# A change to a kernel

A Trainium2 kernel in raw Bass. Each change is traced through the code before it is run; then its result is given, and at the end why.

## The inputs

From the reference program:

~~~python
kernel_name = 'mk_sandwich_d1_jaxref_r8_8b87e7'
~~~

The reference program's inputs, by name, type and shape:

~~~text
L0_attn_hidden_states: float32 [2, 512, 512]
L0_attn_Wq_a: float32 [512, 192]
L0_attn_q_a_ln_w: float32 [192]
L0_attn_Wq_b: float32 [192, 6144]
L0_attn_Wkv_a: float32 [512, 128]
L0_attn_kv_a_ln_w: float32 [64]
L0_attn_Wkv_b: float32 [64, 8192]
L0_attn_Wo: float32 [4096, 512]
L0_ffn_w1q: float32 [1376, 128]
L0_ffn_a1: float32 [2, 512]
L0_ffn_b1: float32 [1376, 2]
L0_ffn_w3q: float32 [1376, 128]
L0_ffn_a3: float32 [2, 512]
L0_ffn_b3: float32 [1376, 2]
L0_ffn_w2q: float32 [512, 344]
L0_ffn_a2: float32 [2, 1376]
L0_ffn_b2: float32 [512, 2]
~~~

## The kernel

This version passes the check below. Parts that the changes do not touch are left out, as marked.

~~~python
import concourse.bass as bass
from concourse import mybir
import numpy as np
F32 = mybir.dt.float32
F32R = mybir.dt.float32r
ALU = mybir.AluOpType
ACT = mybir.ActivationFunctionType
AX = mybir.AxisListType
P = 128
BATCH, SEQ, D = 2, 512, 512
TOK = BATCH * SEQ
TB = TOK // P
QB = SEQ // P
DC = D // P
H, PAIRS = 32, 16
RQ, RKV = 192, 64
NOPE, ROPE, VD = 128, 64, 128
HR = ROPE // 2
LAT = RQ + RKV + ROPE
SCALE = float(NOPE + ROPE) ** -0.5
LN_EPS, RMS_EPS = 1e-5, 1e-6
BIG = 3.0e38
XB = 5
GATE, UP = (5, 6, 0), (7, 2, 1)
YB = (4, 5, 6)
TQ = (XB, 4)
UNITS = 2 * QB
PU = BATCH * UNITS
HID, RANK = 1376, 2
FOLD = 4
W2C = HID // FOLD
RT = (W2C + P - 1) // P
RROWS = [min(P, W2C - P * r) for r in range(RT)]
SQ_COLS = 2 * 2 * P + 2 * RKV + 2 * 2 * ROPE
SV_COLS = 2 * RKV + 2 * D
LORA_SCALE = 0.5
CST_BYTES = 4 * (3 * SEQ + 8)
# ... lines 38 to 40 left out
    def __init__(self, nc, start, end):
        self.nc, self.at, self.end = nc, start, end
    def take(self, name, shape, dt=F32):
        t = self.nc.alloc_sbuf_tensor_at(name, shape, dt, offset=self.at)
        self.at += (4 * int(np.prod(shape[1:])) + 31) // 32 * 32
        assert self.at <= self.end, (name, self.at, self.end)
        return t
def build(nc, x_d, wa_d, lnw_d, cst_d, kcs_d, sq_d, sv_d, w13_d, bs_d, a13_d, a2_d, w2_d, b2_d, out_d):
    wvo_d = nc.dram_tensor("wvo_scratch", [PAIRS, P, D], F32, kind="Internal").ap()
    top = nc.sbuf_usable_end // 32 * 32
    start = (nc.sbuf_base + 63) // 64 * 64
    keep = Map(nc, start, top)
    ident = keep.take("ident", [P, P])
# ... lines 54 to 62 left out
    att = Map(nc, late, top)
    ql_hi = att.take("ql_hi", [P, 2, TOK], F32R)
    ql_lo = att.take("ql_lo", [P, 2, TOK], F32R)
    sq = att.take("sq", [P, SQ_COLS])
# ... lines 67 to 72 left out
    sv = att.take("sv", [P, SV_COLS])
    qt_hi = att.take("qt_hi", [P, BATCH, 2, SEQ], F32R)
    qt_lo = att.take("qt_lo", [P, BATCH, 2, SEQ], F32R)
    small = att.take("small", [P, 64])
    qrot = att.take("qrot", [P, 2, SEQ])
    qswp = att.take("qswp", [P, 2, SEQ])
    ss = att.take("ss", [P, 2, SEQ])
    pr = att.take("pr", [P, 4, SEQ])
    rb = att.take("rb", [P, QB, 2, RKV])
    rsb = att.take("rsb", [P, SEQ])
    vs = att.take("vs", [P, D])
    att.at += 32
    pt = att.take("pt", [P, 2, 2, QB, SEQ])
    negmax = small[:, 0:8]
    rsum = small[:, 8:24]
    rinv = small[:, 24:32]
# ... lines 89 to 145 left out
    bank = [nc.alloc_psum_tensor(f"bank{i}", [P, 512], F32) for i in range(8)]
    def slot(q):
        return (15, 14, 13, 12, 11, 10, 5, 4, 3, 2, 9, 8, 7, 6, 1, 0)[q]
    def product(t):
        return t % 2 if t else 6
    def sems(phase, words):
        return Semaphores((n, nc.alloc_semaphore(f"{phase}_{n}")) for n in words.split())
    f = sems("first", """eps_set table_set stats_made_raw ident_zero ident_made wa_in lnw_in cst_in kcs_in stats_made std_made rstd_made xn_made
        x_turned xt_hi_made xt_split wa_hi_made wa_split lat_made squares_summed std_rms_made rstd_rms_made
        qn_made krot_parts kvn_made qk_turned qk_hi_made qk_split""")
    x_in = [nc.alloc_semaphore(f"x_in{t}") for t in range(TB)]
    a = sems("attention", """s_seen rinv_seen sq_in sv_in wq_made wq_hi_made wq_split q_made q_rotated pe_added qt_hi_made qt_split
        s_made s_masked exp_made p_turned p_moved o_made rinv_made rb_made r_made r_moved o_scaled
        wvo_made wvo_moved wvo_out""")
    c = sems("projection", """xn2_made wv_in0 wv_in1 wv_in2 wv_copied wv_hi_made wv_split o_hi_made o_split o_used x1_in w13_in bs_in a13_in
        dve_step std1_made z_made std2_made fold_made dots_raw dots_made lt_zero y_turned xt2_moved lp_hi_made lp_split""")
# ... lines 162 to 168 left out
    with block:
        @block.sync
        def _(sp):
# ... lines 172 to 176 left out
            sp.dma_start(kcs[:, :, :, :], kcs_d).then_inc(f.kcs_in, 16)
            sp.dma_start(sq[:, :], sq_d[0]).then_inc(a.sq_in, 16)
            for t in range(4, TB):
                sp.dma_start(xa[:, t, :], xb[t]).then_inc(x_in[t], 16)
            sp.dma_start(cst[:, :], cst_d).then_inc(f.cst_in, 16)
            sp.dma_start(sv[:, :], sv_d[0]).then_inc(a.sv_in, 16)
            with nc.sync.Fori(0, PAIRS - 1) as p:
                sp.wait_ge(a.wq_split, p + 1)
                sp.dma_start(sq[:, :], sq_d[bass.ds(p + 1, 1)].rearrange("a p n -> p (a n)")).then_inc(a.sq_in, 16)
                sp.wait_ge(a.wvo_made, p + 1)
                sp.dma_start(sv[:, :], sv_d[bass.ds(p + 1, 1)].rearrange("a p n -> p (a n)")).then_inc(a.sv_in, 16)
                sp.wait_ge(a.wvo_moved, p + 1)
                sp.dma_start(wvo_d[bass.ds(p, 1)].rearrange("a p n -> p (a n)"), vs[:, :]).then_inc(a.wvo_out, 16)
            sp.wait_ge(a.q_made, 4 * PAIRS)
            for k in range(PAIRS // 2):
                if k == 4:
                    sp.wait_ge(a.wvo_moved, PAIRS)
                    sp.dma_start(wvo_d[PAIRS - 1], vs[:, :]).then_inc(a.wvo_out, 16)
                if k >= 3:
                    sp.wait_ge(c.wv_split, 2 * (k - 2))
                if k == PAIRS // 2 - 1:
                    sp.wait_ge(a.wvo_out, 16 * PAIRS)
                sp.dma_start(wv_raw[:, k % 3, :, :], wvo_d[2 * k:2 * k + 2].rearrange("a p n -> p a n"))\
                  .then_inc((c.wv_in0, c.wv_in1, c.wv_in2)[k % 3], 16)
            sp.wait_ge(a.o_scaled, 2 * PAIRS)
            sp.dma_start(x1[:, :, :], xb.rearrange("t p d -> p t d")).then_inc(c.x1_in, 16)
            sp.wait_ge(c.wv_split, PAIRS)
# ... lines 204 to 217 left out
        def _(pool):
            nc.gpsimd.memset(ident[:, :], 0.0).then_inc(f.ident_zero, 1)
            pool.wait_ge(f.ident_zero, 1)
            nc.gpsimd.affine_select(out=ident[:, :], in_=ident[:, :], compare_op=ALU.not_equal, fill=1.0,
                                    base=0, pattern=[[-1, P]], channel_multiplier=1).then_inc(f.ident_made, 1)
            for k in range(DC):
                pool.wait_ge(f.wa_hi_made, k + 1)
                nc.gpsimd.tensor_tensor(wa_lo[:, k, :], wa[:, k, :], wa_hi[:, k, :].bitcast(F32), ALU.subtract)\
                  .then_inc(f.wa_split, 1)
            def add_rotated(gi, h, spread_before=None):
                if spread_before is not None:
                    pool.wait_ge(a.rb_made, spread_before)
                pool.wait_ge(a.q_rotated, gi + 1)
                nc.gpsimd.tensor_tensor(qrot[RKV:P, h, :], qrot[RKV:P, h, :], qswp[RKV:P, h, :], ALU.add)\
                  .then_inc(a.pe_added, 1)
            def spread(m, added, first=False):
                pool.wait_ge(a.pe_added, added)
                pool.wait_ge(a.rinv_made, m + 1)
                if not first:
                    pool.wait_ge(a.r_made, m)
                pool.sem_inc(a.rinv_seen, 1)
                nc.gpsimd.tensor_copy(rb[:, :, :, :],
                                      rinv.rearrange("p (h i) -> p i h", h=2).unsqueeze(3).to_broadcast([P, QB, 2, RKV]))\
                  .then_inc(a.rb_made, 1)
            def body(p, first=False, last=False):
                for h in range(2):
                    add_rotated(4 * p + 2 + h, h, 2 * p if h == 0 and not first else None)
                spread(2 * p, 4 * p + 4, first)
                if not last:
                    for h in range(2):
                        add_rotated(4 * p + 4 + h, h, 2 * p + 1 if h == 0 else None)
                spread(2 * p + 1, 4 * p + (4 if last else 6))
            for h in range(2):
                add_rotated(h, h)
            body(0, first=True)
            with nc.gpsimd.Fori(1, PAIRS - 1) as p:
                body(p)
            body(PAIRS - 1, last=True)
            for hf in range(2):
                for r in range(RT):
                    n = RROWS[r]
                    for k in range(1, FOLD):
                        pool.wait_ge(g.gu_made, 12 * hf + 4 * r + k + 1)
                        if (hf, r, k) != (0, 0, 1):
                            pool.wait_ge(g.fold_added, 3 * (3 * hf + r) + k - 1)
# ... lines 263 to 266 left out
        def _(act):
            def lat_view(t):
                return bank[2 + t % 2]
# ... lines 270 to 279 left out
            def query_hi(gi, b, h, s_done=None):
                act.wait_ge(a.pe_added, gi + 1)
                if s_done is not None:
                    act.wait_ge(a.s_made, s_done)
                nc.scalar.activation(qt_hi[:, b, h, :], qrot[:, h, :], ACT.Copy).then_inc(a.qt_hi_made, 1)
            def exponent(U, k, s_first=False, old=None):
                n = P * (k % QB + 1)
                act.wait_ge(a.s_masked, U + 1)
                if not s_first:
                    act.wait_ge(a.p_turned, U - 3)
                if old is not None:
                    act.wait_ge(a.rinv_made, old)
                nc.scalar.activation(pr[:, k % 4, 0:n], ss[:, k % 2, 0:n], ACT.Exp, bias=negmax[:, k % 8:k % 8 + 1],
                                     scale=-1.0, accum_out=rsum[:, k:k + 1]).then_inc(a.exp_made, 1)
            def move_p(U, k, old=None):
                i, h, b = k % QB, k // QB % 2, k // UNITS
                act.wait_ge(a.p_turned, U + 1)
                if old is not None:
                    act.wait_ge(a.o_made, old)
                nc.scalar.activation(pt[:, b, h, 0:i + 1, i * P:(i + 1) * P],
                                     bank[2 + k % 2][:, 0:(i + 1) * P].rearrange("p (j q) -> p j q", q=P),
                                     ACT.Copy).then_inc(a.p_moved, 1)
            def move_r(m, first=False):
                act.wait_ge(a.r_made, m + 1)
                if not first:
                    act.wait_ge(a.o_scaled, m)
                nc.scalar.activation(rsb[:, :], bank[XB][:, :], ACT.Copy).then_inc(a.r_moved, 1)
            def split_weights(q):
                act.wait_ge((c.wv_in0, c.wv_in1, c.wv_in2)[q // 2 % 3], 16 * (q // 6 + 1))
                nc.scalar.activation(wv[:, slot(q), 0, :], wv_raw[:, q // 2 % 3, q % 2, :], ACT.Copy)\
                  .then_inc(c.wv_hi_made, 1)
            def split_output(t, hh):
                if t:
                    act.wait_ge(c.o_used, 2 * t + hh - 1)
                if hh:
                    act.wait_ge(a.o_scaled, 2 * PAIRS - (1 if t < QB else 0))
                nc.scalar.activation(o_s[:, hh, 0, :, :], ot[:, t, 8 * hh:8 * hh + 8, :], ACT.Copy)\
                  .then_inc(c.o_hi_made, 1)
            def lora_hi(u):
                act.wait_ge(c.y_turned, u + 1)
                nc.scalar.activation(lg[0:96, u * P:(u + 1) * P], bank[4][0:96, 0:P], ACT.Copy,
                                     scale=cst[0:96, 3 * SEQ:3 * SEQ + 1])
                nc.scalar.activation(lu[0:96, u * P:(u + 1) * P], bank[4][0:96, 0:P], ACT.Copy,
                                     scale=cst[0:96, 3 * SEQ + 1:3 * SEQ + 2]).then_inc(c.lp_hi_made, 1)
            def second_deviation(u):
                act.wait_ge(c.dve_step, 9 * u + 7)
                nc.scalar.activation(st2[:, 8:9], st2[:, 7:8], ACT.Sqrt, bias=eps_ln).then_inc(c.std2_made, 1)
            def normalise_sum(u):
                act.wait_ge(c.dve_step, 9 * u + 9)
                if u:
                    act.wait_ge(c.dots_made, u)
                nc.scalar.activation(xn2[:, :], x1[:, u, :], ACT.Identity, scale=st2[:, 11:12],
                                     bias=st2[:, 12:13]).then_inc(c.xn2_made, 1)
            def move_turned(u):
                act.wait_ge(c.y_turned, u + 1)
                nc.scalar.activation(xft[:, u * P:(u + 1) * P], bank[4][:, P:2 * P], ACT.Copy).then_inc(c.xt2_moved, 1)
            def body(p, first=False, last=False):
                for k in range(PU):
                    if last and k == 6:
                        split_output(0, 0)
                    if last and k in (13, 14):
                        if k == 13:
                            act.wait_ge(a.o_made, 2 * PAIRS - 1)
                        split_weights(k - 7)
                    move_p(PU * p + k, k, 2 * p - 1 + k // UNITS if k % UNITS == 0 and not first else None)
                    n = k + 2
                    if n < PU:
                        exponent(PU * p + n, n, first and n < 4, 2 * p if n == UNITS and not first else None)
                    elif not last:
                        exponent(PU * p + n, n - PU, False, 2 * p + 1 if n == PU else None)
                    if k == (3 if first else 1) and not last:
                        weights_hi(p + 1)
                    if k in (2, 4):
                        h = (k - 2) // 2
                        query_hi(4 * p + 2 + h, 1, h, None if first else PU * (p - 1) + UNITS + QB * (h + 1))
                    if k in (10, 12) and not last:
                        h = (k - 10) // 2
                        query_hi(4 * p + 4 + h, 0, h, PU * p + QB * (h + 1))
                    if k == 5 and not first:
                        move_r(2 * p - 1)
                    if k == 12:
                        move_r(2 * p, first)
                    if k == 9:
                        act.wait_ge(a.wvo_made, p + 1)
                        if not first:
                            act.wait_ge(a.wvo_out, 16 * p)
                        nc.scalar.activation(vs[:, :], bank[XB][:, :], ACT.Copy).then_inc(a.wvo_moved, 1)
            act.wait_ge(f.eps_set, 1)
            nc.scalar.activation(eps[:, 2:3], eps_ln, ACT.Sqrt).then_inc(f.table_set, 1)
            def deviation(t):
                act.wait_ge(f.stats_made, t + 1)
                nc.scalar.activation(st1[:, t, 8:9], st1[:, t, 7:8], ACT.Sqrt, bias=eps_ln).then_inc(f.std_made, 1)
# ... lines 372 to 456 left out
            def down_hi(hf, r):
                n = RROWS[r]
                act.wait_ge(g.fold_added, 3 * (3 * hf + r + 1))
                nc.scalar.activation(fs_hi[0:n, hf, r, :], fs[0:n, hf, r, :], ACT.Copy).then_inc(g.fs_hi_made, 1)
            def lora_down_hi(hf):
                act.wait_ge(g.la_made, RT * (hf + 1))
                nc.scalar.activation(l2[:, hf, :], bank[3][:, :], ACT.Copy, scale=LORA_SCALE).then_inc(g.l2_hi_made, 1)
# ... lines 464 to 504 left out
        def _(dve):
            def weights_lo(w):
                dve.wait_ge(a.wq_hi_made, w + 1)
                pv = bank[XB][:, 0:4 * RKV].rearrange("p (k h n) -> p k h n", k=2, h=2)
                rv = sq[:, SQ_COLS - 4 * ROPE:SQ_COLS].rearrange("p (k h n) -> p k h n", k=2, h=2)
                for cols, src in ((slice(0, RKV), pv), (slice(RKV, P), rv)):
                    nc.vector.tensor_tensor(w1_lo[:, :, cols], src[:, 0], w1_hi[:, :, cols].bitcast(F32), ALU.subtract)
                    last = nc.vector.tensor_tensor(w2[64:P, :, cols], src[64:P, 1], w2[64:P, :, cols].bitcast(F32),
                                                   ALU.subtract)
                last.then_inc(a.wq_split, 1)
            def rotate_swapped(gi, h, first=False):
                dve.wait_ge(a.q_made, gi + 1)
                if not first:
                    dve.wait_ge(a.pe_added, gi - 1)
                G = bank[6 + h]
                nc.vector.tensor_tensor(qswp[64:96, h, :], G[96:128, :], sin1[96:128, :], ALU.mult)
                nc.vector.tensor_tensor(qswp[96:128, h, :], G[64:96, :], sin1[64:96, :], ALU.mult)
            def rotate_own(gi, h, first=False):
                if not first:
                    dve.wait_ge(a.qt_split, gi - 1)
                nc.vector.tensor_tensor(qrot[:, h, :], bank[6 + h][:, :], cos1, ALU.mult).then_inc(a.q_rotated, 1)
            def query_lo(gi, b, h):
                dve.wait_ge(a.qt_hi_made, gi + 1)
                nc.vector.tensor_tensor(qt_lo[:, b, h, :], qrot[:, h, :], qt_hi[:, b, h, :].bitcast(F32), ALU.subtract)\
                  .then_inc(a.qt_split, 1)
            def mask_and_max(U, k, first=False):
                n = P * (k % QB + 1)
                dve.wait_ge(a.s_made, U + 1)
                if not first:
                    dve.wait_ge(a.exp_made, U - 1)
                dve.sem_inc(a.s_seen, 1)
                nc.vector.tensor_tensor_reduce(out=ss[:, k % 2, 0:n], in0=bank[k % 2][:, 0:n], in1=mask[:, SEQ - n:SEQ],
                                               scale=-SCALE, scalar=3.4e38, op0=ALU.add, op1=ALU.min,
                                               accum_out=negmax[:, k % 8:k % 8 + 1]).then_inc(a.s_masked, 1)
            def invert(m, b, first=False):
                dve.wait_ge(a.exp_made, UNITS * (m + 1))
                if not first:
                    dve.wait_ge(a.rb_made, m)
                nc.vector.reciprocal(rinv, rsum[:, UNITS * b:UNITS * (b + 1)]).then_inc(a.rinv_made, 1)
            def scale_o(m, p, b):
                dve.wait_ge(a.r_moved, m + 1)
                dve.wait_ge(a.o_made, m + 1)
                nc.vector.tensor_tensor(ot[:, b * QB:(b + 1) * QB, bass.ds(p, 1), :].rearrange("p t a n -> p t (a n)"),
                                        bank[4][:, :].rearrange("p (t n) -> p t n", t=QB),
                                        rsb[:, :].rearrange("p (t n) -> p t n", t=QB), ALU.mult).then_inc(a.o_scaled, 1)
            def split_weights(q):
                raw = wv_raw[:, q // 2 % 3, q % 2, :]
                if q < 6:
                    dve.wait_ge((c.wv_in0, c.wv_in1, c.wv_in2)[q // 2], 16)
                    nc.vector.tensor_copy(wv[:, slot(q), 0, :], raw).then_inc(c.wv_copied, 1)
                    dve.wait_ge(c.wv_copied, q + 1)
                else:
                    dve.wait_ge(c.wv_hi_made, q - 5)
                nc.vector.tensor_tensor(wv[:, slot(q), 1, :], raw, wv[:, slot(q), 0, :].bitcast(F32), ALU.subtract)\
                  .then_inc(c.wv_split, 1)
            def split_output(t, hh):
                dve.wait_ge(c.o_hi_made, 2 * t + hh + 1)
                nc.vector.tensor_tensor(o_s[:, hh, 1, :, :], ot[:, t, 8 * hh:8 * hh + 8, :],
                                        o_s[:, hh, 0, :, :].bitcast(F32), ALU.subtract).then_inc(c.o_split, 1)
            def lora_lo(u):
                dve.wait_ge(c.lp_hi_made, u + 1)
                for k, l in enumerate((lg, lu)):
                    last = nc.vector.scalar_tensor_tensor(l[64:96, u * P:(u + 1) * P], bank[4][64:96, 0:P],
                                                          cst[64:96, 3 * SEQ + k:3 * SEQ + k + 1],
                                                          l[64:96, u * P:(u + 1) * P].bitcast(F32),
                                                          ALU.mult, ALU.subtract)
                last.then_inc(c.lp_split, 1)
            def body(p, first=False, last=False):
                for k in range(PU):
                    n = k + 2
                    if n < PU or not last:
                        mask_and_max(PU * p + n, n % PU)
                    if last and k == 7:
                        split_output(0, 0)
                    if last and k >= 8:
                        split_weights(k - 8)
                    if k == (4 if first else 2) and not last:
                        weights_lo(p + 1)
                    b, r, gi = (1, k, 4 * p + 2) if k < UNITS else (0, k - UNITS, 4 * p + 4)
                    if k < UNITS or not last:
                        if first and k in (1, 2):
                            rotate_swapped(gi + k - 1, k - 1)
                            if k == 1:
                                rotate_own(gi, 0)
                        elif first and k == 3:
                            rotate_own(gi + 1, 1)
                        elif r == 1:
                            rotate_swapped(gi + 1, 1)
                        elif r in (0, 2) and not (first and k == 0):
                            rotate_own(gi + r // 2, r // 2)
                        if r in (3, 5):
                            query_lo(gi + r // 2 - 1, b, r // 2 - 1)
                        if r == 7 and not last:
                            rotate_swapped(gi + 2, 0)
                    if k == 6 and not first:
                        scale_o(2 * p - 1, p - 1, 1)
                    if k == 13:
                        scale_o(2 * p, p, 0)
                    if k == 7:
                        invert(2 * p, 0, first)
                    if k == 15:
                        invert(2 * p + 1, 1)
            nc.vector.memset(eps_ln, LN_EPS)
            nc.vector.memset(eps_rms, RMS_EPS).then_inc(f.eps_set, 1)
            def moments(t):
                dve.wait_ge(x_in[t], 16)
                nc.vector.bn_stats(st1[:, t, 0:6], xa[:, t, :]).then_inc(f.stats_made_raw, 1)
                dve.wait_ge(f.stats_made_raw, t + 1)
                nc.vector.bn_aggr(st1[:, t, 6:8], st1[:, t, 0:6]).then_inc(f.stats_made, 1)
            def normalise(t):
                dve.wait_ge(f.std_made, t + 1)
                nc.vector.reciprocal(st1[:, t, 9:10], st1[:, t, 8:9]).then_inc(f.rstd_made, 1)
                dve.wait_ge(f.rstd_made, t + 1)
                nc.vector.tensor_scalar(xn[:, t, :], xa[:, t, :], st1[:, t, 6:7], st1[:, t, 9:10],
                                        ALU.subtract, ALU.mult).then_inc(f.xn_made, 1)
            moments(0)
            for t in range(TB + 4):
# ... lines 622 to 667 left out
                if t in (TB, TB + 1):
                    rotate_swapped(t - TB, t - TB, first=True)
                    rotate_own(t - TB, t - TB, first=True)
                if t in (TB + 1, TB + 3):
                    h = (t - TB - 1) // 2
                    query_lo(h, 0, h)
                if t in (TB + 2, TB + 3):
                    mask_and_max(t - TB - 2, t - TB - 2, first=True)
            body(0, first=True)
# ... lines 677 to 679 left out
            split_weights(8)
            split_weights(9)
            split_output(0, 1)
            scale_o(2 * PAIRS - 1, PAIRS - 1, 1)
            steps = [0]
            def step(ins, sem):
                steps[0] += 1
                ins.then_inc(sem, 1)
                dve.wait_ge(sem, steps[0])
            def statistics(st, src, sem):
                step(nc.vector.bn_stats(st[:, 0:6], src), sem)
                step(nc.vector.bn_aggr(st[:, 6:8], st[:, 0:6]), sem)
            def second_scale(u):
                dve.wait_ge(c.std2_made, u + 1)
                step(nc.vector.reciprocal(st2[:, 11:12], st2[:, 8:9]), c.dve_step)
                step(nc.vector.tensor_scalar(st2[:, 12:13], st2[:, 6:7], st2[:, 11:12], -1.0, ALU.mult, ALU.mult),
                     c.dve_step)
            def fold_sum(u):
                dve.wait_ge(c.xn2_made, u + 1)
                if u >= 2:
                    dve.wait_ge(c.y_turned, u - 1)
                nc.vector.tensor_reduce(fold[:, u % 2, :], xn2[:, :].rearrange("p (c n) -> p n c", c=DC), AX.X, ALU.add)\
                  .then_inc(c.fold_made, 1)
# ... lines 703 to 717 left out
            def split_gate(n):
                r, k = n // FOLD, n % FOLD
                cols = slice(k * W2C + r * P, k * W2C + r * P + RROWS[r])
                dve.wait_ge(g.w_hi_made, 2)
                nc.vector.tensor_tensor(w13_lo[:, :, cols], w13[:, :, cols], w13_hi[:, :, cols].bitcast(F32),
                                        ALU.subtract).then_inc(g.w_split, 1)
            for q in range(10, PAIRS):
                split_weights(q)
            split_output(1, 0)
            nc.vector.memset(lt[:, :, :], 0.0).then_inc(c.lt_zero, 1)
            for t in range(TB + 1):
# ... lines 729 to 765 left out
            def down_lo(hf, r):
                n = RROWS[r]
                dve.wait_ge(g.fs_hi_made, 3 * hf + r + 1)
                nc.vector.tensor_tensor(fs_lo[0:n, hf, r, :], fs[0:n, hf, r, :], fs_hi[0:n, hf, r, :].bitcast(F32),
                                        ALU.subtract).then_inc(g.fs_split, 1)
            def lora_down_lo(hf):
                dve.wait_ge(g.l2_hi_made, hf + 1)
                nc.vector.scalar_tensor_tensor(l2[:, hf, :], bank[3][:, :], cst[:, 3 * SEQ + 2:3 * SEQ + 3],
                                               l2[:, hf, :].bitcast(F32), ALU.mult, ALU.subtract).then_inc(g.l2_split, 1)
# ... lines 775 to 842 left out
        def _(pe):
            def three(out, w_hi, w_lo, x_hi, x_lo, start, stop):
                nc.tensor.matmul(out, w_hi, x_hi, start=start, stop=False)
                nc.tensor.matmul(out, w_hi, x_lo, start=False, stop=False)
                return nc.tensor.matmul(out, w_lo, x_hi, start=False, stop=stop)
            def absorb_query(w):
                pe.wait_ge(a.sq_in, 16 * (w + 1))
                for k in range(2):
                    for h in range(2):
                        last = nc.tensor.matmul(bank[XB][:, (2 * k + h) * RKV:(2 * k + h + 1) * RKV],
                                                sq[:, (2 * h + k) * P:(2 * h + k + 1) * P],
                                                sq[:, 4 * P + h * RKV:4 * P + (h + 1) * RKV], start=True, stop=True)
                last.then_inc(a.wq_made, 1)
            def query(gi, b, h, w=None, first=False):
                if w is not None:
                    pe.wait_ge(a.wq_split, w + 1)
                if not first:
                    pe.wait_ge(a.q_rotated, gi - 1)
                out, tok = bank[6 + h][:, :], slice(b * SEQ, (b + 1) * SEQ)
                three(out, w1_hi[:, h, :], w1_lo[:, h, :], ql_hi[:, 0, tok], ql_lo[:, 0, tok], True, False)
                nc.tensor.matmul(out, w2[:, h, :], ql_hi[:, 1, tok], start=False, stop=False)
                nc.tensor.matmul(out, w2[:, h, :], ql_lo[:, 1, tok], start=False, stop=True).then_inc(a.q_made, 1)
            def scores(U, k, gi, first=False):
                i, h, b = k % QB, k // QB % 2, k // UNITS
                if i == 0:
                    pe.wait_ge(a.qt_split, gi + 1)
                if not first:
                    pe.wait_ge(a.s_masked, U - 1)
                keys = slice(b * SEQ, b * SEQ + (i + 1) * P)
                three(bank[k % 2][:, 0:(i + 1) * P], qt_hi[:, b, h, i * P:(i + 1) * P], qt_lo[:, b, h, i * P:(i + 1) * P],
                      kt_hi[:, keys], kt_lo[:, keys], True, True).then_inc(a.s_made, 1)
            def turn_p(U, k, first=False):
                pe.wait_ge(a.exp_made, U + 1)
                if not first:
                    pe.wait_ge(a.p_moved, U - 1)
                for j in range(k % QB + 1):
                    last = nc.tensor.transpose(bank[2 + k % 2][:, j * P:(j + 1) * P], pr[:, k % 4, j * P:(j + 1) * P],
                                               ident[:, :])
                last.then_inc(a.p_turned, 1)
            def output(m, b, js, first=False):
                if 0 in js:
                    pe.wait_ge(a.p_moved, UNITS * (m + 1))
                    if not first:
                        pe.wait_ge(a.o_scaled, m)
                for j in js:
                    for h in range(2):
                        last = nc.tensor.matmul(bank[4][RKV * h:RKV * (h + 1), j * P:SEQ], kvn[:, QB * b + j, 0:RKV],
                                                pt[:, b, h, j, j * P:SEQ], start=(j == 0), stop=(j == QB - 1),
                                                skip_group_check=True)
                if QB - 1 in js:
                    last.then_inc(a.o_made, 1)
            def turn_r(m):
                pe.wait_ge(a.rb_made, m + 1)
                for i in range(QB):
                    last = nc.tensor.transpose(bank[XB][:, i * P:(i + 1) * P], rb[:, i, :, :].rearrange("p h n -> p (h n)"),
                                               ident[:, :])
                last.then_inc(a.r_made, 1)
            def absorb_output(p):
                pe.wait_ge(a.sv_in, 16 * (p + 1))
                for h in range(2):
                    last = nc.tensor.matmul(bank[XB][RKV * h:RKV * (h + 1), :], sv[:, h * RKV:(h + 1) * RKV],
                                            sv[:, 2 * RKV + h * D:2 * RKV + (h + 1) * D], start=True, stop=True)
                last.then_inc(a.wvo_made, 1)
            def project(t, hh, ks=range(PAIRS // 2)):
                pe.wait_ge(c.o_split, 2 * t + hh + 1)
                if t >= 2 and hh == 0:
                    pe.wait_ge(c.z_made, t - 1)
                for k in ks:
                    q = 8 * hh + k
                    if t == 0:
                        pe.wait_ge(c.wv_split, q + 1)
                    last = three(bank[product(t)][:, :], o_s[:, hh, 0, k, :], o_s[:, hh, 1, k, :],
                                 wv[:, slot(q), 0, :], wv[:, slot(q), 1, :], q == 0, q == PAIRS - 1)
                if PAIRS // 2 - 1 in ks:
                    last.then_inc(c.o_used, 1)
            def body(p, first=False, last=False):
                for k in range(PU):
                    n = k + 2
                    if n < PU:
                        scores(PU * p + n, n, 4 * p + n // QB)
                    elif not last:
                        scores(PU * p + n, n - PU, 4 * p + 4)
                    if k == (2 if first else 0) and not last:
                        if first:
                            pe.wait_ge(f.qk_split, TB - 1)
                        else:
                            pe.wait_ge(a.r_moved, 2 * p - 1)
                        absorb_query(p + 1)
                    if k == 1 and not first:
                        output(2 * p - 1, 1, [0])
                    if k == 2 and not first:
                        output(2 * p - 1, 1, [1])
                    if k == 3 and not first:
                        output(2 * p - 1, 1, [2, 3])
                    if k == 4 and not first:
                        if last:
                            pe.wait_ge(a.r_moved, 2 * p - 1)
                        else:
                            pe.wait_ge(a.wq_split, p + 2)
                        turn_r(2 * p - 1)
                    if k == 8:
                        if first:
                            pe.wait_ge(a.wq_split, p + 2)
                        else:
                            pe.wait_ge(a.r_moved, 2 * p)
                        absorb_output(p)
                    if k in (5, 7) and not last:
                        query(4 * p + 4 + k // 7, 0, k // 7, p + 1)
                    if k == 9:
                        output(2 * p, 0, [0], first)
                    if k == 10:
                        output(2 * p, 0, [1, 2, 3])
                    if last and k in (11, 12, 13, 14, 15):
                        project(0, 0, {11: (0,), 12: (1,), 13: (2,), 14: (3, 4), 15: (5,)}[k])
                    if k == 11:
                        pe.wait_ge(a.wvo_moved, p + 1)
                        turn_r(2 * p)
                    if k in (13, 15) and not last:
                        query(4 * p + 6 + k // 15, 1, k // 15)
                    turn_p(PU * p + k, k, first and k < 2)
                    if first and k < 2:
                        if k == 0:
                            pe.wait_ge(f.qk_split, TB)
                        query(2 + k, 1, k)
# ... lines 967 to 1013 left out
            def turn_y(u):
                pe.wait_ge(c.fold_made, u + 1)
                pe.wait_ge(c.dots_made, u + 1)
                if u:
                    pe.wait_ge(c.xt2_moved, u)
                    pe.wait_ge(c.lp_split, u)
                nc.tensor.transpose(bank[4][:, P:2 * P], fold[:, u % 2, :], ident[:, :])
                nc.tensor.transpose(bank[4][0:96, 0:P], lt[:, u % 2, :], ident[:, :]).then_inc(c.y_turned, 1)
            pe.wait_ge(a.r_moved, 2 * PAIRS - 1)
            turn_r(2 * PAIRS - 1)
            pe.wait_ge(a.s_masked, PU * PAIRS)
            project(0, 0, (6, 7))
            project(0, 1)
# ... lines 1027 to 1032 left out
            def gate_or_up(which, G, n, hf):
                r, k = n // FOLD, n % FOLD
                rows, j, tok = RROWS[r], k * W2C + r * P, slice(hf * SEQ, (hf + 1) * SEQ)
                out = bank[(GATE, UP)[which][G % 3]][0:rows, :]
                three(out, w13_hi[:, which, j:j + rows], w13_lo[:, which, j:j + rows], xf_hi[:, tok], xf_lo[:, tok],
                      True, False)
                return nc.tensor.matmul(out, bs_s[:, j:j + rows], (lg, lu)[which][0:96, tok], start=False, stop=True)
# ... lines 1040 to 1053 left out
            for hf in range(2):
                for n in range(12):
                    G = 12 * hf + n
# ... lines 1057 to 1095 left out
def kernel(**inputs):
    import concourse.bacc as bacc
    from concourse.bass_utils import run_bass_kernel_spmd
    I = {k.removeprefix("L0_"): np.asarray(v) for k, v in inputs.items()}
# ... lines 1100 to 1102 left out
    def put(shape, *parts):
        a = np.zeros(shape, f32)
        for at, v in parts:
            a[at] = v
        return a
# ... lines 1108 to 1133 left out
    sq = np.concatenate([qT.reshape(PAIRS, P, -1), kT.reshape(PAIRS, P, -1), pe[:, :P].reshape(PAIRS, P, -1),
                         np.concatenate([pe[:, P:], pe[:, P:]], 1).reshape(PAIRS, P, -1)], 2)
    vT = wkv[:, :, NOPE:].transpose(1, 2, 0).reshape(PAIRS, 2, VD, RKV).transpose(0, 2, 1, 3)
    wo = I["attn_Wo"].reshape(PAIRS, 2, VD, D).transpose(0, 2, 1, 3)
    sv = np.concatenate([vT.reshape(PAIRS, P, -1), wo.reshape(PAIRS, P, -1)], 2)
# ... lines 1139 to 1152 left out
    args = [nc.dram_tensor(k, v.shape, F32, kind="ExternalInput").ap() for k, v in arrays.items()]
    out = nc.dram_tensor("out", x.shape, F32, kind="ExternalOutput").ap()
# ... lines 1155 to 1158 left out
~~~

## The check

Each version is built for the chip and then run in the instruction-level simulator with its race detector on. The run must end, and the outputs must be finite and agree with the reference within bounds. A version can fail by a data race, a semaphore race, a deadlock, NaN or inf, wrong values, a read of memory that it has not written, or a refusal by the build. The simulator fills memory that was never written with NaN and refuses most reads of bytes that still belong to an earlier tile.

## Change 1, to the kernel above

~~~diff
--- before.py
+++ after.py
@@ -46,6 +46,7 @@
         assert self.at <= self.end, (name, self.at, self.end)
         return t
 def build(nc, x_d, wa_d, lnw_d, cst_d, kcs_d, sq_d, sv_d, w13_d, bs_d, a13_d, a2_d, w2_d, b2_d, out_d):
+    rinv_d = nc.dram_tensor("rinv_scratch", [2, QB, P], F32, kind="Internal").ap()
     wvo_d = nc.dram_tensor("wvo_scratch", [PAIRS, P, D], F32, kind="Internal").ap()
     top = nc.sbuf_usable_end // 32 * 32
     start = (nc.sbuf_base + 63) // 64 * 64
@@ -78,10 +79,10 @@
     qswp = att.take("qswp", [P, 2, SEQ])
     ss = att.take("ss", [P, 2, SEQ])
     pr = att.take("pr", [P, 4, SEQ])
-    rb = att.take("rb", [P, QB, 2, RKV])
+    r8 = att.take("r8", [2 * QB, P])
     rsb = att.take("rsb", [P, SEQ])
     vs = att.take("vs", [P, D])
-    att.at += 32
+    att.at += 32 + 4 * (QB * 2 * RKV - P)
     pt = att.take("pt", [P, 2, 2, QB, SEQ])
     negmax = small[:, 0:8]
     rsum = small[:, 8:24]
@@ -154,8 +155,8 @@
         x_turned xt_hi_made xt_split wa_hi_made wa_split lat_made squares_summed std_rms_made rstd_rms_made
         qn_made krot_parts kvn_made qk_turned qk_hi_made qk_split""")
     x_in = [nc.alloc_semaphore(f"x_in{t}") for t in range(TB)]
-    a = sems("attention", """s_seen rinv_seen sq_in sv_in wq_made wq_hi_made wq_split q_made q_rotated pe_added qt_hi_made qt_split
-        s_made s_masked exp_made p_turned p_moved o_made rinv_made rb_made r_made r_moved o_scaled
+    a = sems("attention", """s_seen sq_in sv_in wq_made wq_hi_made wq_split q_made q_rotated pe_added qt_hi_made qt_split
+        s_made s_masked exp_made p_turned p_moved o_made rinv_made r_made r_moved r_out r_in o_scaled
         wvo_made wvo_moved wvo_out""")
     c = sems("projection", """xn2_made wv_in0 wv_in1 wv_in2 wv_copied wv_hi_made wv_split o_hi_made o_split o_used x1_in w13_in bs_in a13_in
         dve_step std1_made z_made std2_made fold_made dots_raw dots_made lt_zero y_turned xt2_moved lp_hi_made lp_split""")
@@ -180,21 +181,49 @@
                 sp.dma_start(xa[:, t, :], xb[t]).then_inc(x_in[t], 16)
             sp.dma_start(cst[:, :], cst_d).then_inc(f.cst_in, 16)
             sp.dma_start(sv[:, :], sv_d[0]).then_inc(a.sv_in, 16)
-            with nc.sync.Fori(0, PAIRS - 1) as p:
-                sp.wait_ge(a.wq_split, p + 1)
-                sp.dma_start(sq[:, :], sq_d[bass.ds(p + 1, 1)].rearrange("a p n -> p (a n)")).then_inc(a.sq_in, 16)
-                sp.wait_ge(a.wvo_made, p + 1)
-                sp.dma_start(sv[:, :], sv_d[bass.ds(p + 1, 1)].rearrange("a p n -> p (a n)")).then_inc(a.sv_in, 16)
+            def send_r(m):
+                sp.wait_ge(a.r_moved, m + 1)
+                sp.dma_start(rinv_d.rearrange("h i q -> (h i) q"), r8[:, :]).then_inc(a.r_out, 16)
+                sp.wait_ge(a.r_out, 16 * (m + 1))
+                for h in range(2):
+                    sp.dma_start(rsb[RKV * h:RKV * (h + 1), :].rearrange("p (o n) -> p o n", o=1),
+                                 rinv_d[h:h + 1].rearrange("h i q -> h (i q)").unsqueeze(0).to_broadcast([RKV, 1, SEQ]))\
+                      .then_inc(a.r_in, 16)
+            def load_sq(p):
+                sp.wait_ge(a.wq_split, p)
+                sp.dma_start(sq[:, :], sq_d[bass.ds(p, 1)].rearrange("a p n -> p (a n)")).then_inc(a.sq_in, 16)
+            def load_sv(p):
+                sp.wait_ge(a.wvo_made, p)
+                sp.dma_start(sv[:, :], sv_d[bass.ds(p, 1)].rearrange("a p n -> p (a n)")).then_inc(a.sv_in, 16)
+            def store_wvo(p):
                 sp.wait_ge(a.wvo_moved, p + 1)
                 sp.dma_start(wvo_d[bass.ds(p, 1)].rearrange("a p n -> p (a n)"), vs[:, :]).then_inc(a.wvo_out, 16)
+            load_sq(1)
+            load_sq(2)
+            send_r(0)
+            load_sv(1)
+            store_wvo(0)
+            with nc.sync.Fori(1, PAIRS - 2) as p:
+                send_r(2 * p - 1)
+                load_sq(p + 2)
+                send_r(2 * p)
+                load_sv(p + 1)
+                store_wvo(p)
+            send_r(2 * PAIRS - 5)
+            send_r(2 * PAIRS - 4)
+            load_sv(PAIRS - 1)
+            store_wvo(PAIRS - 2)
+            send_r(2 * PAIRS - 3)
             sp.wait_ge(a.q_made, 4 * PAIRS)
             for k in range(PAIRS // 2):
+                if k == 3:
+                    send_r(2 * PAIRS - 2)
                 if k == 4:
-                    sp.wait_ge(a.wvo_moved, PAIRS)
-                    sp.dma_start(wvo_d[PAIRS - 1], vs[:, :]).then_inc(a.wvo_out, 16)
+                    store_wvo(PAIRS - 1)
                 if k >= 3:
                     sp.wait_ge(c.wv_split, 2 * (k - 2))
                 if k == PAIRS // 2 - 1:
+                    send_r(2 * PAIRS - 1)
                     sp.wait_ge(a.wvo_out, 16 * PAIRS)
                 sp.dma_start(wv_raw[:, k % 3, :, :], wvo_d[2 * k:2 * k + 2].rearrange("a p n -> p a n"))\
                   .then_inc((c.wv_in0, c.wv_in1, c.wv_in2)[k % 3], 16)
@@ -224,32 +253,29 @@
                 pool.wait_ge(f.wa_hi_made, k + 1)
                 nc.gpsimd.tensor_tensor(wa_lo[:, k, :], wa[:, k, :], wa_hi[:, k, :].bitcast(F32), ALU.subtract)\
                   .then_inc(f.wa_split, 1)
-            def add_rotated(gi, h, spread_before=None):
-                if spread_before is not None:
-                    pool.wait_ge(a.rb_made, spread_before)
+            def add_rotated(gi, h):
                 pool.wait_ge(a.q_rotated, gi + 1)
                 nc.gpsimd.tensor_tensor(qrot[RKV:P, h, :], qrot[RKV:P, h, :], qswp[RKV:P, h, :], ALU.add)\
                   .then_inc(a.pe_added, 1)
-            def spread(m, added, first=False):
+            def query_lo(gi, b, h, added):
                 pool.wait_ge(a.pe_added, added)
-                pool.wait_ge(a.rinv_made, m + 1)
-                if not first:
-                    pool.wait_ge(a.r_made, m)
-                pool.sem_inc(a.rinv_seen, 1)
-                nc.gpsimd.tensor_copy(rb[:, :, :, :],
-                                      rinv.rearrange("p (h i) -> p i h", h=2).unsqueeze(3).to_broadcast([P, QB, 2, RKV]))\
-                  .then_inc(a.rb_made, 1)
-            def body(p, first=False, last=False):
-                for h in range(2):
-                    add_rotated(4 * p + 2 + h, h, 2 * p if h == 0 and not first else None)
-                spread(2 * p, 4 * p + 4, first)
-                if not last:
+                pool.wait_ge(a.qt_hi_made, gi + 1)
+                nc.gpsimd.tensor_tensor(qt_lo[:, b, h, :], qrot[:, h, :], qt_hi[:, b, h, :].bitcast(F32), ALU.subtract)\
+                  .then_inc(a.qt_split, 1)
+            def body(p, last=False):
+                for b in (1,) if last else (1, 0):
+                    gi = 4 * p + (2 if b else 4)
+                    pool.wait_ge(a.qt_split, gi)
                     for h in range(2):
-                        add_rotated(4 * p + 4 + h, h, 2 * p + 1 if h == 0 else None)
-                spread(2 * p + 1, 4 * p + (4 if last else 6))
-            for h in range(2):
-                add_rotated(h, h)
-            body(0, first=True)
+                        add_rotated(gi + h, h)
+                    for h in range(2):
+                        query_lo(gi + h, b, h, gi + 2)
+            add_rotated(0, 0)
+            query_lo(0, 0, 0, 1)
+            pool.wait_ge(a.qt_split, 1)
+            add_rotated(1, 1)
+            query_lo(1, 0, 1, 2)
+            body(0)
             with nc.gpsimd.Fori(1, PAIRS - 1) as p:
                 body(p)
             body(PAIRS - 1, last=True)
@@ -299,11 +325,13 @@
                 nc.scalar.activation(pt[:, b, h, 0:i + 1, i * P:(i + 1) * P],
                                      bank[2 + k % 2][:, 0:(i + 1) * P].rearrange("p (j q) -> p j q", q=P),
                                      ACT.Copy).then_inc(a.p_moved, 1)
-            def move_r(m, first=False):
+            def move_r(m, turned=None, first=False):
                 act.wait_ge(a.r_made, m + 1)
+                if turned is not None:
+                    act.wait_ge(a.p_turned, turned)
                 if not first:
                     act.wait_ge(a.o_scaled, m)
-                nc.scalar.activation(rsb[:, :], bank[XB][:, :], ACT.Copy).then_inc(a.r_moved, 1)
+                nc.scalar.activation(r8[:, :], bank[2][0:2 * QB, 3 * P:], ACT.Copy).then_inc(a.r_moved, 1)
             def split_weights(q):
                 act.wait_ge((c.wv_in0, c.wv_in1, c.wv_in2)[q // 2 % 3], 16 * (q // 6 + 1))
                 nc.scalar.activation(wv[:, slot(q), 0, :], wv_raw[:, q // 2 % 3, q % 2, :], ACT.Copy)\
@@ -341,6 +369,10 @@
                         if k == 13:
                             act.wait_ge(a.o_made, 2 * PAIRS - 1)
                         split_weights(k - 7)
+                    if k == 0 and not first:
+                        move_r(2 * p - 1, PU * p + 1)
+                    if k == UNITS:
+                        move_r(2 * p, PU * p + UNITS + 1, first)
                     move_p(PU * p + k, k, 2 * p - 1 + k // UNITS if k % UNITS == 0 and not first else None)
                     n = k + 2
                     if n < PU:
@@ -355,11 +387,7 @@
                     if k in (10, 12) and not last:
                         h = (k - 10) // 2
                         query_hi(4 * p + 4 + h, 0, h, PU * p + QB * (h + 1))
-                    if k == 5 and not first:
-                        move_r(2 * p - 1)
-                    if k == 12:
-                        move_r(2 * p, first)
-                    if k == 9:
+                    if k == 10:
                         act.wait_ge(a.wvo_made, p + 1)
                         if not first:
                             act.wait_ge(a.wvo_out, 16 * p)
@@ -523,10 +551,6 @@
                 if not first:
                     dve.wait_ge(a.qt_split, gi - 1)
                 nc.vector.tensor_tensor(qrot[:, h, :], bank[6 + h][:, :], cos1, ALU.mult).then_inc(a.q_rotated, 1)
-            def query_lo(gi, b, h):
-                dve.wait_ge(a.qt_hi_made, gi + 1)
-                nc.vector.tensor_tensor(qt_lo[:, b, h, :], qrot[:, h, :], qt_hi[:, b, h, :].bitcast(F32), ALU.subtract)\
-                  .then_inc(a.qt_split, 1)
             def mask_and_max(U, k, first=False):
                 n = P * (k % QB + 1)
                 dve.wait_ge(a.s_made, U + 1)
@@ -539,10 +563,10 @@
             def invert(m, b, first=False):
                 dve.wait_ge(a.exp_made, UNITS * (m + 1))
                 if not first:
-                    dve.wait_ge(a.rb_made, m)
+                    dve.wait_ge(a.r_made, m)
                 nc.vector.reciprocal(rinv, rsum[:, UNITS * b:UNITS * (b + 1)]).then_inc(a.rinv_made, 1)
             def scale_o(m, p, b):
-                dve.wait_ge(a.r_moved, m + 1)
+                dve.wait_ge(a.r_in, 32 * (m + 1))
                 dve.wait_ge(a.o_made, m + 1)
                 nc.vector.tensor_tensor(ot[:, b * QB:(b + 1) * QB, bass.ds(p, 1), :].rearrange("p t a n -> p t (a n)"),
                                         bank[4][:, :].rearrange("p (t n) -> p t n", t=QB),
@@ -574,6 +598,10 @@
                     n = k + 2
                     if n < PU or not last:
                         mask_and_max(PU * p + n, n % PU)
+                    if k == 7:
+                        invert(2 * p, 0, first)
+                    if k == 15:
+                        invert(2 * p + 1, 1)
                     if last and k == 7:
                         split_output(0, 0)
                     if last and k >= 8:
@@ -592,18 +620,12 @@
                             rotate_swapped(gi + 1, 1)
                         elif r in (0, 2) and not (first and k == 0):
                             rotate_own(gi + r // 2, r // 2)
-                        if r in (3, 5):
-                            query_lo(gi + r // 2 - 1, b, r // 2 - 1)
                         if r == 7 and not last:
                             rotate_swapped(gi + 2, 0)
                     if k == 6 and not first:
                         scale_o(2 * p - 1, p - 1, 1)
                     if k == 13:
                         scale_o(2 * p, p, 0)
-                    if k == 7:
-                        invert(2 * p, 0, first)
-                    if k == 15:
-                        invert(2 * p + 1, 1)
             nc.vector.memset(eps_ln, LN_EPS)
             nc.vector.memset(eps_rms, RMS_EPS).then_inc(f.eps_set, 1)
             def moments(t):
@@ -668,9 +690,6 @@
                 if t in (TB, TB + 1):
                     rotate_swapped(t - TB, t - TB, first=True)
                     rotate_own(t - TB, t - TB, first=True)
-                if t in (TB + 1, TB + 3):
-                    h = (t - TB - 1) // 2
-                    query_lo(h, 0, h)
                 if t in (TB + 2, TB + 3):
                     mask_and_max(t - TB - 2, t - TB - 2, first=True)
             body(0, first=True)
@@ -680,7 +699,6 @@
             split_weights(8)
             split_weights(9)
             split_output(0, 1)
-            scale_o(2 * PAIRS - 1, PAIRS - 1, 1)
             steps = [0]
             def step(ins, sem):
                 steps[0] += 1
@@ -722,6 +740,8 @@
                 nc.vector.tensor_tensor(w13_lo[:, :, cols], w13[:, :, cols], w13_hi[:, :, cols].bitcast(F32),
                                         ALU.subtract).then_inc(g.w_split, 1)
             for q in range(10, PAIRS):
+                if q == 12:
+                    scale_o(2 * PAIRS - 1, PAIRS - 1, 1)
                 split_weights(q)
             split_output(1, 0)
             nc.vector.memset(lt[:, :, :], 0.0).then_inc(c.lt_zero, 1)
@@ -871,10 +891,12 @@
                 keys = slice(b * SEQ, b * SEQ + (i + 1) * P)
                 three(bank[k % 2][:, 0:(i + 1) * P], qt_hi[:, b, h, i * P:(i + 1) * P], qt_lo[:, b, h, i * P:(i + 1) * P],
                       kt_hi[:, keys], kt_lo[:, keys], True, True).then_inc(a.s_made, 1)
-            def turn_p(U, k, first=False):
+            def turn_p(U, k, first=False, r=None):
                 pe.wait_ge(a.exp_made, U + 1)
                 if not first:
                     pe.wait_ge(a.p_moved, U - 1)
+                if r is not None:
+                    turn_r(r)
                 for j in range(k % QB + 1):
                     last = nc.tensor.transpose(bank[2 + k % 2][:, j * P:(j + 1) * P], pr[:, k % 4, j * P:(j + 1) * P],
                                                ident[:, :])
@@ -892,11 +914,8 @@
                 if QB - 1 in js:
                     last.then_inc(a.o_made, 1)
             def turn_r(m):
-                pe.wait_ge(a.rb_made, m + 1)
-                for i in range(QB):
-                    last = nc.tensor.transpose(bank[XB][:, i * P:(i + 1) * P], rb[:, i, :, :].rearrange("p h n -> p (h n)"),
-                                               ident[:, :])
-                last.then_inc(a.r_made, 1)
+                pe.wait_ge(a.rinv_made, m + 1)
+                nc.tensor.transpose(bank[2][0:2 * QB, 3 * P:], rinv, ident[:, :]).then_inc(a.r_made, 1)
             def absorb_output(p):
                 pe.wait_ge(a.sv_in, 16 * (p + 1))
                 for h in range(2):
@@ -926,40 +945,29 @@
                         if first:
                             pe.wait_ge(f.qk_split, TB - 1)
                         else:
-                            pe.wait_ge(a.r_moved, 2 * p - 1)
+                            pe.wait_ge(a.wvo_moved, p)
                         absorb_query(p + 1)
                     if k == 1 and not first:
                         output(2 * p - 1, 1, [0])
                     if k == 2 and not first:
-                        output(2 * p - 1, 1, [1])
-                    if k == 3 and not first:
-                        output(2 * p - 1, 1, [2, 3])
-                    if k == 4 and not first:
-                        if last:
-                            pe.wait_ge(a.r_moved, 2 * p - 1)
-                        else:
-                            pe.wait_ge(a.wq_split, p + 2)
-                        turn_r(2 * p - 1)
-                    if k == 8:
-                        if first:
-                            pe.wait_ge(a.wq_split, p + 2)
-                        else:
-                            pe.wait_ge(a.r_moved, 2 * p)
-                        absorb_output(p)
+                        output(2 * p - 1, 1, [1, 2, 3])
                     if k in (5, 7) and not last:
                         query(4 * p + 4 + k // 7, 0, k // 7, p + 1)
                     if k == 9:
+                        if last:
+                            pe.wait_ge(a.wvo_moved, p)
+                        else:
+                            pe.wait_ge(a.wq_split, p + 2)
+                        absorb_output(p)
                         output(2 * p, 0, [0], first)
                     if k == 10:
                         output(2 * p, 0, [1, 2, 3])
                     if last and k in (11, 12, 13, 14, 15):
                         project(0, 0, {11: (0,), 12: (1,), 13: (2,), 14: (3, 4), 15: (5,)}[k])
-                    if k == 11:
-                        pe.wait_ge(a.wvo_moved, p + 1)
-                        turn_r(2 * p)
                     if k in (13, 15) and not last:
                         query(4 * p + 6 + k // 15, 1, k // 15)
-                    turn_p(PU * p + k, k, first and k < 2)
+                    turn_p(PU * p + k, k, first and k < 2,
+                           2 * p if k == UNITS else 2 * p - 1 if k == 0 and not first else None)
                     if first and k < 2:
                         if k == 0:
                             pe.wait_ge(f.qk_split, TB)
@@ -1019,7 +1027,6 @@
                     pe.wait_ge(c.lp_split, u)
                 nc.tensor.transpose(bank[4][:, P:2 * P], fold[:, u % 2, :], ident[:, :])
                 nc.tensor.transpose(bank[4][0:96, 0:P], lt[:, u % 2, :], ident[:, :]).then_inc(c.y_turned, 1)
-            pe.wait_ge(a.r_moved, 2 * PAIRS - 1)
             turn_r(2 * PAIRS - 1)
             pe.wait_ge(a.s_masked, PU * PAIRS)
             project(0, 0, (6, 7))
~~~

### Trace

1. Hunks in order.
   - `rinv_d` is a new DRAM scratch [2, 4, 128].
   - `rb` (2048 B) becomes `r8` [8, 128] (512 B), and the gap grows to 32+1536.
   - Semaphores: `rinv_seen` and `rb_made` go, `r_out` and `r_in` come.
   - SP: new `send_r`, and the loads and stores are reordered around it.
   - Pool: `spread` goes, `query_lo` comes.
   - ACT: `move_r` reads bank 2 into `r8` at k=0 and k=8; the `vs` copy moves to k=10.
   - DVE: `query_lo` goes, `invert` moves earlier, `scale_o` waits on `r_in`, and the last `scale_o` moves to q==12.
   - PE: `turn_r` becomes one transpose into bank 2 inside `turn_p`; `absorb_output` moves to k=9; the waits around XB change; the final `r_moved` wait goes.

2. Space. Old: 2048+2048+2048+32. New: 512+2048+2048+1568. Both are 6176 B, so `pt` keeps its address. `rsb` and `vs` shift down by 1536 B, inside the same span.

3. Values. `rinv` column h*4+i holds unit k=h*4+i of its batch. The transpose of [128, 8] gives 8 rows of 128 in `bank[2][0:8, 384:512]`. `r8` row (h i) goes to `rinv_d[h, i]`, and each `rsb` half h receives i*128+q across 64 partitions. That is the old layout of `rsb`. Shapes are [64, 1, 512] on both sides, the source alone repeats, and DMA touches no PSUM. Every byte is written before it is read.

4. Does `rinv_d` or `rsb` get overwritten early? `send_r(m+1)` needs `r_moved` m+2. ACT waits `o_scaled` m+1 before that, and `scale_o(m)` waits `r_in` 32(m+1), the full count of both DMAs. The first DMA is waited with `r_out` 16(m+1) before the dependent reads, as the Trainium skill's DMA page demands. One chain closes `r8`, `rinv_d` and `rsb`.

5. Bank 2 in the body. At k=8, `turn_p` waits `p_moved` U-1, so `move_p(U-2)`, the previous bank 2 reader, is finished before `turn_r`. The unit k=8 transposes write columns 0:128, disjoint from 384:512. ACT waits `p_turned` U+1 before `move_r`. PE's next bank 2 write is U+2, behind `p_moved` U+1, and ACT issues `move_r` before that `move_p`. At k=0 with p=1 or p=15 the same numbers apply; the prior bank 2 user was k=14, three blocks wide, columns 0:384. No collision.

6. Bank 2 at the end. `turn_r(31)` waits only `rinv_made` 32, which needs `exp_made` 256. That exponent is issued at ACT k=13, before `move_p(254)` reads bank 2. `turn_p(255)` waits only `p_moved` 254. Can the transpose collide with that read? The question turns on where `output(31)` stands. In the earlier code DVE ran `scale_o(31)`, waiting `o_made` 32, before `split_weights(10)`, and PE's printed `project(0, 1)` waits `wv_split` 11 and beyond. So `output(31)` must precede `project(0, 1)` on PE, and the printed run `turn_r`, `s_masked`, `project`, `project` has no room for it. It stands earlier, and its `p_moved` wait is 256. This orders `move_p(254)` before `turn_r(31)`. The call itself is in left-out lines, but the dependence fixes its position.

7. SP coverage. `load_sq`: 1, 2, then p+2 for p=1..13 gives 3..15. `load_sv`: 1, 2..14, 15. `store_wvo`: 0, 1..13, 14, 15. `send_r`: 0; 1..26 in the loop; 27, 28, 29; 30 at k=3; 31 at k=7. Each once, in order.

8. SP for deadlock, trip p=5.
   - `send_r(9)` needs ACT k=0.
   - `load_sq(7)` needs `wq_split` 7, DVE k=2.
   - `send_r(10)` needs ACT k=8, thus `o_scaled` 10 from DVE k=6, thus `r_in` 320 from `send_r(9)`.
   - `load_sv(6)` needs PE k=9, and `store_wvo(5)` needs ACT k=10.
   All go forward. In the tail, `send_r(30)` needs ACT k=8 of p=15, and `wv_split` 2 comes from DVE k=9. Before `send_r(31)` the wait is `wv_split` 10, reached before DVE's `scale_o(31)`. Splits 10..11 use load k=5, issued earlier; splits 14..15 use load k=7, after `send_r(31)`. DVE stands at q==12 waiting `r_in` 1024, which needs ACT's final `move_r`, left out. No printed cycle.

9. PE blocking on `rinv_made` inside `turn_p`. k=8 needs DVE k=7, whose mask needs scores 9, issued at PE k=7, and `exp_made` 16p+8 from ACT k=5. k=0 needs DVE k=15 of the previous trip, whose mask needs scores 16p+1, already issued. `invert` waits `r_made` m, so `rinv` is not overwritten under PE.

10. Pool queue. In body p, gi=4p+2: it waits `qt_split` gi, adds two, then subtracts two. DVE's `rotate_own(gi+1, 1)` waits only `qt_split` gi, from the previous group, so both adds are reachable. ACT `query_hi` at k=2 and 4 needs `pe_added` gi+1 and gi+2. For p=0, DVE k=3 waits `qt_split` 2, given by the prologue. No cycle. Pool touches SBUF only and waits `pe_added` before reading its own sums.

11. WAR on `qt_lo`: Pool waits `qt_hi_made`, and ACT waited `s_made` of the last score using that slot. `qrot` is rewritten after `qt_split`, which is behind both readers.

12. XB. `absorb_query(p+1)` waits `wvo_moved` p, the last reader. `absorb_output(p)` waits `wq_split` p+2, behind ACT's and DVE's weight reads. In the last trip it waits `wvo_moved` 15. `vs` keeps its `wvo_out` wait.

13. Aliases. Layout of `wv`, `o_s` and the first-phase buffers is left out, as are ACT's last `move_r` and its waits before splits 10 to 15. Moving `qt_lo` writing from DVE to Pool may lose a wait of DVE that covered a first-phase reader sharing those bytes, and a hidden `o_scaled` 32 wait before ACT's split 10 would lock with q==12. Neither can be shown from printed lines.

14. Forecast. Every printed chain closes. The riskiest new access is `turn_r(31)` into bank 2 beside `move_p(254)`, closed by `pe.wait_ge(a.p_moved, UNITS * (m + 1))` in `output(31)`. The remaining doubt is in the left-out tail and aliases. A pass is expected.

Verdict before the run: it passes the check (chance of passing: 75 in 100).

### Result

The version passed the check. It also gave the right result on a Trainium2 chip.

## Why change 1 passed

A near version failed with a data race:

~~~text
RaceCondition: Serialization hazard (Pool instruction with Q7 core 4 reading SBUF partitions 64-79 then Pool instruction with Q7 core 0 reading SBUF partitions 64-79): the earlier instruction is Pool instruction #19 and engine Pool is only synchronized with Pool instructions through #18 when the current instruction issues; two Q7 cores both reading, or both writing, the same 16 SBUF partitions at the same time can corrupt data and hang the Pool engine (seen on trn2 hardware). Make the Pool engine wait for the earlier instruction's completion before it issues the current one.
Earlier instruction:
[cut]
~~~

From that version to this one:

~~~diff
--- before.py
+++ after.py
@@ -83,5 +83,5 @@
     rsb = att.take("rsb", [P, SEQ])
     vs = att.take("vs", [P, D])
-    att.at += 32
+    att.at += 32 + 4 * (QB * 2 * RKV - P)
     pt = att.take("pt", [P, 2, 2, QB, SEQ])
     negmax = small[:, 0:8]
@@ -266,4 +266,5 @@
                 for b in (1,) if last else (1, 0):
                     gi = 4 * p + (2 if b else 4)
+                    pool.wait_ge(a.qt_split, gi)
                     for h in range(2):
                         add_rotated(gi + h, h)
@@ -275,5 +276,4 @@
             add_rotated(1, 1)
             query_lo(1, 0, 1, 2)
-            pool.wait_ge(a.qt_split, 2)
             body(0)
             with nc.gpsimd.Fori(1, PAIRS - 1) as p:
~~~

The riskiest place is the Pool queue, where `query_lo` now alternates with `add_rotated`. `query_lo` reads `qrot[:, h, :]` from partition 0, so core 4 serves partitions 64-79. `add_rotated` reads `qrot[RKV:P, h, :]` from partition 64, so core 0 serves them. The message states the deciding rule: the earlier Pool instruction must complete before the later one issues. The Trainium skill's GPSIMD page supports it, since consecutive Pool instructions are no barrier between cores.

`pool.wait_ge(a.qt_split, gi)` heads every group of `body`. `query_lo(gi - 1)` raises `qt_split` to gi, so all earlier subtractions are complete. The opposite order is closed by `pool.wait_ge(a.pe_added, added)`.

Apart from the prologue's wait for `qt_split` 1, which covers gi = 1, the near version had only `pool.wait_ge(a.qt_split, 2)` before `body(0)`, which covers gi = 2. At gi = 4, `add_rotated` waits `q_rotated` 5. The DVE instruction behind it waited only `qt_split` 3, so `query_lo(3)` may still run. That is likely the reported pair, and it fits a message one instruction short: #19 against #18. The message names no source lines. In the kernel before the change, DVE did the subtraction and Pool had no `query_lo`.

The trace in hindsight. The pass was forecast, but the main risk was not closed. Step 10 quotes both Pool groups and their `qt_split` wait, yet asks only about deadlock and about Pool "reading its own sums". It never compares start partition 0 with 64. Step 14 then calls `turn_r(31)` "the riskiest new access"; the near run puts the fragile place in Pool's `body`. On recount, 6176 B, `r_in` 320, `wv_split` 10 and `exp_made` 256 all hold. Steps 6 and 13 rest on left-out lines: the place of `output(31)`, ACT's last `move_r`, and the aliases. The clean run settles these doubts for the checker, and the chip result was right.

To carry over. When work moves onto Pool, compare the start partitions of neighbouring Pool instructions; where different cores reach the same 16 partitions, look for a wait on the earlier one's completion, since a count one short leaves it open.
